# A change to a kernel

A Trainium2 kernel in Tile for eight cores. Each change is traced through the code before it is run; then its result is given, and at the end why.

## The kernel

This version passes the check below. Parts that the changes do not touch are left out, as marked.

~~~python
import concourse.bass as bass
from concourse import mybir
from concourse.libnrt import PhysicalAddress, get_dma_mask_from_physical, logical_to_physical_core_id
BF = mybir.dt.bfloat16
F32 = mybir.dt.float32
ALU = mybir.AluOpType
ACT = mybir.ActivationFunctionType
AX = mybir.AxisListType.X
ET = mybir.EngineType
# ... lines 10 to 23 stand in the diff
        "L0_attn_Wo": (None, ALL),
        "L0_ffn_w_fc": (ALL, None),
        "L0_ffn_w_proj": (None, ALL),
    }
def flat(ap):
    return ap.rearrange("p a b -> p (a b)")
class Group:
    def __init__(self, tag, shape, dt, closers):
        self.tags = tag if isinstance(tag, tuple) else (tag,)
        self.tag, self.shape, self.dt, self.closers = None, shape, dt, closers
        self.end = 0.0
        self.t = None
class Op:
    __slots__ = ("eng", "dur", "fn", "deps", "rel", "tab", "open", "close", "prio", "start", "end", "lat", "idx", "bias", "npred", "succ", "ready", "stage")
class Planner:
    def __init__(self, bufs):
        self.ops, self.lastw, self.readers, self.bufs, self.stage = [], {}, {}, bufs, ""
    def op(self, eng, dur, fn=None, r=(), w=(), rel=0.0, tab=None, open=None, close=None, lat=0.15, after=(), bias=0.0):
        o = Op()
        o.eng, o.dur, o.fn, o.rel, o.tab, o.open, o.close, o.lat = eng, dur, fn, rel, tab, open, close, lat
        deps = set(after)
        for k in r:
            if k in self.lastw:
                deps.add(self.lastw[k])
            self.readers.setdefault(k, []).append(o)
        for k in w:
            deps.update(self.readers.pop(k, ()))
            if k in self.lastw:
                deps.add(self.lastw[k])
            self.lastw[k] = o
        deps.discard(o)
        o.deps, o.idx, o.start, o.bias, o.stage = deps, len(self.ops), None, bias, self.stage
        self.ops.append(o)
        return o
    def plan(self, bias, switch_cost=1.3, slack=0.05):
# ... lines 59 to 67 left out
        free, atab, opened = {}, None, {}
# ... lines 69 to 73 left out
        while left:
            best = None
            for e, l in avail.items():
# ... lines 77 to 80 left out
                for o in l:
                    t, tag = o.ready, None
                    if o.open is not None:
                        tb = None
                        for tg in o.open.tags:
                            gs = opened.setdefault(tg, [])
# ... lines 87 to 122 left out
            if o.close is not None:
                o.close.closers -= 1
                o.close.end = max(o.close.end, o.end + 0.1)
# ... lines 126 to 129 left out
                q.ready = max(q.ready, o.end + o.lat)
                if q.npred == 0:
                    avail.setdefault(q.eng, []).append(q)
            out.append(o)
        out.sort(key=lambda o: (o.start, o.idx))
        return out
def kernel(tc, ins, outs):
    nc = tc.nc
    out = outs[0]
    pe, dve, act, pool, sp = nc.tensor, nc.vector, nc.scalar, nc.gpsimd, nc.sync
# ... lines 140 to 146 stand in the diff
    identf = T([128, 128], F32, "identf")
    ones = T([128, 1], BF, "ones")
# ... lines 149 to 165 stand in the diff
    ginv = T([128, 2], F32, "ginv")
    rampB = T([4, 4, 128], F32, "rampB")
    w4 = T([4, 128], F32, "w4")
    tdw = T([128, 4], F32, "tdw")
# ... lines 170 to 176 stand in the diff
    x1 = [T([128, 512], F32, f"x1{i}") for i in range(2)]
    P = [T([128, 4, 129], F32, f"P{i}") for i in range(2)]
    d0 = T([128, 512], F32, "d0")
    m1 = T([128, 512], F32, "m1")
    m0 = T([128, 512], F32, "m0")
    d2 = T([128, 512], F32, "d2")
    EB = T([128, 2, 4, 129], BF, "EB")
    EV = T([128, 4, 129], BF, "EV")
    EY = T([128, 4, 128], BF, "EY")
    EQ = T([128, 2, 512], BF, "EQ")
    AB = [T([128, 2, 4, 129], BF, f"AB{i}") for i in range(2)]
    den = T([128, 4, 128], BF, "den")
# ... lines 189 to 227 stand in the diff
        if g.t is None:
            g.t = ps.tile(g.shape, g.dt, name="ps_" + g.tag, tag=g.tag, bufs=BUFS[g.tag])
        return g.t
    def c_ident():
        pool.memset(ident[:], 1.0)
        pool.affine_select(out=ident[:], in_=ident[:], compare_op=ALU.is_equal, fill=0.0, base=0,
                           pattern=[[1, 128]], channel_multiplier=-1)
    def c_idx():
        pool.iota(idx[:, 0:128], pattern=[[1, 128]], base=128, channel_multiplier=-1,
                  allow_small_or_imprecise_dtypes=True)
        pool.iota(idx[:, 128:256], pattern=[[1, 128]], base=0, channel_multiplier=-1,
                  allow_small_or_imprecise_dtypes=True)
    def c_tri():
        pool.memset(tri, 1.0)
        pool.affine_select(out=tri, in_=tri, compare_op=ALU.is_ge, fill=0.0, base=0,
# ... lines 243 to 252 left out
    def c_dve():
        dve.memset(ones[:], 1.0)
        dve.memset(sqs[:], 0.0)
        dve.memset(onesf, 1.0)
        dve.memset(nhalf[:], -0.5)
        dve.memset(pmc[:, 0:1], CLIP)
        dve.memset(pmc[:, 1:2], -CLIP)
    op("G", 0.4, c_ident, w=["ident"], rel=1.3)
    op("G", 0.4, c_idx, w=["d2"], rel=1.3)
    op("G", 0.4, c_identf, w=["identf"], rel=1.3)
    op("G", 0.4, c_tri, w=["sq0"], rel=1.3)
    op("G", 0.5, c_ramp, w=["ramp"], rel=1.3)
    op("V", 0.5, c_dve, w=["ones", "m1", "nhalf", "pmc", "sqs"])
    op("V", 0.14, lambda: dve.tensor_scalar(idx[:, 128:256], idx[:, 128:256], 0.0, None, ALU.max), r=["d2"], w=["d2"])
    def c_mem0():
        pool.memset(P[0][:, :, 0:1], NEG)
        pool.memset(EB[:, :, :, 0:1], 0.0)
# ... lines 270 to 276 stand in the diff
    def ld(eng, t, w, key, o, i):
        def f():
            with nc.allow_non_contiguous_dma(reason="small parameter vectors"):
# ... lines 280 to 290 stand in the diff
        op("X", 0.0, lambda: cc.wait_inc(cc.sems[i], 16, acquire=[dst]), r=["dma" + name], w=["ev" + name])
    def prep_rows(raw, key, on_act=False):
        g = group("w", [128, 512], BF)
        def f():
            t = opened(g)
            for c in range(4):
                pe.transpose(t[:, c * 128 : (c + 1) * 128], raw[:, c * 128 : (c + 1) * 128], ident[:])
        op("P", 0.3, f, r=[key, "ident"], w=[key + "t"], open=g)
        if on_act:
# ... lines 300 to 317 stand in the diff
            t = opened(g)
            for e in range(2):
                for b in range(4):
                    pe.transpose(t[:, e * 512 + b * 128 : e * 512 + (b + 1) * 128], raw4[:, b, e * 128 : (e + 1) * 128], ident[:])
        def cp():
            for e in range(2):
                dve.tensor_scalar(rawf[:, e * 512 : (e + 1) * 512], g.t[:, e * 512 : (e + 1) * 512],
                                  nw[:, e : e + 1], None, ALU.mult)
        op("P", 0.6, f, r=key + ["ident"], w=[key[0] + "t"], open=g)
        if scaled:
            op("V", 0.8, cp, r=[key[0] + "t", "nw"], w=key, close=g)
# ... lines 329 to 389 stand in the diff
       r=["evgam", "m1"], w=["gg"], open=gg)
    def f_gam():
        dve.tensor_reduce(gsc[:], gg.t[:].rearrange("p a b -> p b a"), AX, ALU.add)
        dve.tensor_scalar(gsc[:], gsc[:], 1.0 / (2048 * 512), None, ALU.mult)
        dve.tensor_scalar(ginv[:], gsc[:], 1e-6, None, ALU.add)
        dve.reciprocal(ginv[:], ginv[:])
    op("V", 0.8, f_gam, r=["gg"], w=["gsc", "ginv"], close=gg)
    for j, (keys, parts) in enumerate(((("fcr0", "fcr1"), [fcraw[:, 0, :], fcraw[:, 1, :]]),
                                       (("pjr", "pjr"), [pjraw[:, 0:512], pjraw[:, 512:1024]]))):
        for k, raw in zip(keys, parts):
            def f_tern(raw=raw, j=j):
                dve.tensor_scalar(m0[:], raw, ginv[:, j : j + 1], 1.0, ALU.mult, ALU.min)
                dve.tensor_scalar(m0[:], m0[:], -1.0, MAGIC, ALU.max, ALU.add)
                dve.tensor_scalar(raw, m0[:], MAGIC, None, ALU.subtract)
# ... lines 404 to 418 stand in the diff
    op("V", 0.2, f_td, r=["tdw", "tub"], w=["tdw128", "cwu"])
    op("G", 0.5, c_mem0, w=["P0c", "EBc", "EVc"], rel=6.0)
    def chunk(n, t, j):
        pl.stage = f"c{n}{t}"
# ... lines 423 to 456 stand in the diff
            for a2 in range(2 if t else 1):
                nh = 2 if t else 4
                g = group("s", [128, nh, t + 1, 128])
                si = nsd[0] % 3
                nsd[0] += 1
                h0 = hh + 2 * a2
                sd = sdb[si][:].rearrange("p (a n m) -> p a n m", a=nh, n=t + 1)
                def f_s(g=g, h0=h0, nh=nh):
                    s = opened(g)
                    for a in range(nh):
# ... lines 467 to 517 stand in the diff
        op("V", 0.6, lambda: dve.bn_stats(st1[t][:], X[:]), r=[f"x1{t}"], w=[f"st1{t}"])
        def f_mv():
            dve.bn_aggr(mv1[t][:], st1[t][:])
            dve.tensor_scalar(rs1[t][:], mv1[t][:, 1:2], 1e-5, None, ALU.add)
        op("V", 0.3, f_mv, r=[f"st1{t}"], w=[f"mv1{t}", f"rs1{t}"])
        op("G", 0.5, lambda: pool.tensor_tensor(rs1[t][:], rs1[t][:], nhalf[:, 0:1], ALU.pow), r=[f"rs1{t}"], w=[f"rs1{t}"])
        op("V", 0.46, lambda: dve.tensor_scalar(X[:], X[:], mv1[t][:, 0:1], rs1[t][:], ALU.subtract, ALU.mult),
           r=[f"rs1{t}", f"mv1{t}"], w=[f"x1{t}"])
    def wkv(t):
        pl.stage = f"wkv{t}"
        X = x1[t]
        gk = group("k", [128, 4, 128])
        gu = group("u", [128, 512], closers=2)
        Pt, ABt = P[t], AB[t]
        prev = Pt[:, :, 0:128]
        vs = vT[:, :, t * 128 : (t + 1) * 128]
# ... lines 534 to 543 left out
            op("G", 0.2, lambda: pool.tensor_tensor(Pt[:, :, 0:1], P[0][:, :, 128:129], tdw128[:].unsqueeze(2), ALU.add),
               r=["P0", "P0_0", "P0_1", "P0_2", "tdw128"], w=["P1c"])
# ... lines 546 to 550 left out
            op("V", 0.38, lambda c=c: dve.tensor_tensor_scan(Pt[:, c, 1:129], zero_bc, gk.t[:, c, :], Pt[:, c, 0:1], ALU.add, ALU.max),
               r=[f"kp{t}", f"P{t}c", "zero"], w=[f"P{t}"] if c == 3 else [f"P{t}_{c}"])
        op("V", 0.6, lambda: dve.tensor_tensor(f4(d0[:]), prev, gk.t[:], ALU.subtract),
           r=[f"P{t}", f"P{t}_0", f"P{t}_1", f"P{t}_2", f"P{t}c", f"kp{t}"], w=["d0"], close=gk)
# ... lines 555 to 559 left out
            op("V", 0.34, lambda: dve.tensor_scalar(m1[:], d0[:], -1.0, 0.0, ALU.mult, ALU.min), r=["d0"], w=["m1"])
            op("V", 0.34, lambda: dve.tensor_scalar(m0[:], d0[:], 0.0, None, ALU.min), r=["d0"], w=["m0"])
        op("G", 1.2, lambda: pool.tensor_tensor(f4(d2[:]), f4(d0[:]), cwu[:].unsqueeze(2).to_broadcast([128, 4, 128]), ALU.add),
           r=["d0", "cwu"], w=["d2"])
# ... lines 564 to 569 left out
        op("V", 0.34, lambda: dve.tensor_tensor(EV[:, :, 1:129], EB[:, 1, :, 1:129], vs, ALU.mult), r=["EB1", "vT"], w=["EV"])
        op("G", 1.1, lambda: pool.tensor_tensor(f4(EQ[:, 0, :]), f4(EQ[:, 1, :]), vs, ALU.mult), r=["EQ1", "vT"], w=["EQ0"])
        op("V", 1.12, lambda: dve.tensor_tensor_scan(flat(ABt[:, 1]), flat(EB[:, 0]), flat(EB[:, 1]), 0.0, ALU.mult, ALU.add),
           r=["EB0", "EB1", "EBc"], w=[f"AB1{t}"])
        op("V", 1.12, lambda: dve.tensor_tensor_scan(flat(ABt[:, 0]), flat(EB[:, 0]), flat(EV[:]), 0.0, ALU.mult, ALU.add),
           r=["EB0", "EV", "EBc", "EVc"], w=[f"AB0{t}"])
        op("V", 0.34, lambda: dve.tensor_tensor(den[:], EY[:], ABt[:, 1, :, 0:128], ALU.mult), r=["EY", f"AB1{t}"], w=["den"])
        op("V", 0.34, lambda: dve.tensor_tensor(den[:], den[:], f4(EQ[:, 1, :]), ALU.add), r=["EQ1"], w=["den"])
        op("A", 0.52, lambda: act.activation(d0[:], flat(den[:]), ACT.Ln), r=["den"], w=["d0"], tab="nle", lat=0.25)
        op("A", 0.52, lambda: act.activation(flat(den[:]), d0[:], ACT.Exp, scale=-1.0), r=["d0"], w=["den"], tab="nle", lat=0.25)
        op("V", 0.34, lambda: dve.tensor_tensor(EY[:], EY[:], ABt[:, 0, :, 0:128], ALU.mult), r=[f"AB0{t}"], w=["EY"])
        op("V", 0.34, lambda: dve.tensor_tensor(EY[:], EY[:], f4(EQ[:, 0, :]), ALU.add), r=["EQ0"], w=["EY"])
        op("V", 0.34, lambda: dve.tensor_tensor(EY[:], EY[:], den[:], ALU.mult), r=["den"], w=["EY"])
        def f_y():
            for c in range(4):
                pe.matmul(gu.t[:, c * 128 : (c + 1) * 128], lhsT=EY[:, c, :], rhs=ident[:], start=False, stop=(c == 3))
        op("P", 0.27, f_y, r=["EY", "ident"], w=[f"u{t}"])
        return gu
# ... lines 588 to 616 stand in the diff
            for b in range(4):
                pe.matmul(p[:, b * 128 : (b + 1) * 128], lhsT=la["sw4"][:, b : b + 1].to_broadcast([128, 128]), rhs=identf[:],
                          start=True, stop=True)
        op("P", 1.05, f, r=["sw4", "identf"], w=["swp"], open=g)
        op("A", 0.5, lambda: act.activation(la["swb"][:], g.t[:], ACT.Copy, scale=-1.0), r=["swp"], w=["swb"], close=g)
    def ln2(t, gu):
# ... lines 623 to 629 stand in the diff
        def f_ve():
            dve.tensor_scalar(S(2), S(1), 1e-5, None, ALU.add)
            dve.tensor_scalar(S(3), S(1), 1.0 + 1e-6, 1e-11, ALU.mult, ALU.add)
        op("V", 0.14, f_ve, r=[K("mv")], w=[K("ve")])
        op("G", 0.66, lambda: pool.tensor_tensor(S(2, 4), S(2, 4), nhalf[:], ALU.pow), w=[K("ve")])
        op("V", 0.46, lambda: dve.tensor_scalar(la["junk"][:], la["xb", t][:], 0.0, None, ALU.add, ALU.min, accum_out=S(7)),
           r=[K("xb")], w=[K("mn"), "junk"])
        op("V", 0.2, lambda: dve.tensor_reduce(S(8), S(6, 8), AX, ALU.max, apply_absolute_value=True), r=[K("mx"), K("mn")], w=[K("gam")])
        op("V", 0.2, lambda: dve.tensor_scalar(S(9, 11), pmc[:], S(8), None, ALU.mult), r=[K("gam"), "pmc"], w=[K("hl")])
        op("V", 0.33, lambda: dve.tensor_scalar(la["xb", t][:], la["xb", t][:], S(9), S(10), ALU.min, ALU.max), r=[K("hl")], w=[K("xb")])
        g = group("w", [128, 512], BF)
        def f():
            p = opened(g)
            for c in range(4):
                pe.transpose(p[:, c * 128 : (c + 1) * 128], la["xb", t][:, c * 128 : (c + 1) * 128], ident[:])
        op("P", 0.27, f, r=[K("xb")], w=[K("xp")], open=g)
        op("V", 0.33, lambda: dve.tensor_copy(la["x2T", t][:], g.t[:]), r=[K("xp")], w=[K("x2T")], close=g)
# ... lines 647 to 653 left out
    def ffn(t):
        pl.stage = f"fc{t}"
        S = lambda a, b=None: la["sm", t][:, a : (b or a + 1)]
        K = lambda n: f"{n}_{t}"
        H = lambda q: la["h", t][:, q * 512 : (q + 1) * 512]
        sth = lambda: la["sth", t]
        ext = lambda: la["ext", t]
# ... lines 661 to 663 left out
            def f(g=g, e=e, rg=rg):
                p = opened(g)
                for c in range(4):
                    pe.matmul(p[:], lhsT=la["x2T", t][:, c * 128 : (c + 1) * 128],
                              rhs=ev_fc[:, 4 * rg : 4 * rg + 4, e * 512 + c * 128 : e * 512 + (c + 1) * 128],
                              start=(c == 0), stop=(c == 3))
# ... lines 670 to 672 left out
            op("V", 0.34, lambda q=q: dve.tensor_scalar(la["junk"][:], H(q), 0.0, None, ALU.add, ALU.max, accum_out=ext()[:, 0, q : q + 1]),
               r=[K(f"h{q}")], w=[K(f"ex{q}"), "junk"], lat=0.05)
            op("V", 0.34, lambda q=q: dve.tensor_scalar(la["junk"][:], H(q), 0.0, None, ALU.add, ALU.min, accum_out=ext()[:, 1, q : q + 1]),
               r=[K(f"h{q}")], w=[K(f"en{q}"), "junk"], lat=0.05)
# ... lines 677 to 681 left out
        pl.stage = f"pj{t}"
# ... lines 683 to 689 left out
        for q in range(4):
            op("V", 0.33, lambda q=q: dve.tensor_scalar(H(q), H(q), S(13), S(14), ALU.min, ALU.max), r=[K("hh")], w=[K(f"h{q}")])
            g = group("w", [128, 512], BF)
            def f(g=g, q=q):
                p = opened(g)
                for c in range(4):
                    pe.transpose(p[:, c * 128 : (c + 1) * 128], H(q)[:, c * 128 : (c + 1) * 128], ident[:])
            op("P", 0.27, f, r=[K(f"h{q}")], w=[K(f"tp{q}")], open=g)
            hT = lambda q=q: flat(la["hT", t][:, 4 * q : 4 * q + 4, :])
            if q % 2 == 0 and t:
                op("V", 0.33, lambda g=g, hT=hT: dve.tensor_copy(hT(), g.t[:]), r=[K(f"tp{q}")], w=[K(f"hT{q}")], close=g)
# ... lines 701 to 703 left out
            def f(q=q):
                p = opened(ga)
                for k in range(4 * q, 4 * q + 4):
                    e, r = k // 8, k % 8
                    pe.matmul(p[:], lhsT=la["hT", t][:, k, :], rhs=ev_pj[:, r, e * 512 : (e + 1) * 512], start=(k == 0), stop=(k == 15))
            op("P", 1.05, f, r=[K(f"hT{q}"), "evpj"], w=[K("pj")], open=ga if q == 0 else None)
        def f_rh():
# ... lines 711 to 713 left out
            pool.tensor_tensor(S(16), S(16), nhalf[:, 0:1], ALU.pow)
            pool.tensor_tensor(S(16), S(16), gsc[:, 1:2], ALU.mult)
            pool.tensor_tensor(S(17), S(11), S(16), ALU.mult)
        op("V", 0.1, lambda: dve.tensor_reduce(S(16), sth()[:, 1, :], AX, ALU.add), r=[K(f"hq{q}") for q in range(4)], w=[K("rh")])
        op("G", 1.5, f_rh, r=[K("mh")], w=[K("rh")])
        op("V", 0.66, lambda: dve.scalar_tensor_tensor(la["x2", t][:], la["swb"][:], S(17), la["x2", t][:], ALU.mult, ALU.add),
           r=[K("rh"), "swb"], w=[K("x2")])
        u3 = lambda: la["u3", t][:]
        op("V", 0.66, lambda: dve.scalar_tensor_tensor(u3(), ga.t[:], S(16), la["x2", t][:], ALU.mult, ALU.add),
           r=[K("pj"), K("x2"), K("rh")], w=[K("u3")], close=ga)
        op("V", 0.6, lambda: dve.bn_stats(la["st", t][:, 6:12], u3()), r=[K("u3")], w=[K("st3")])
        def f_mv():
            dve.bn_aggr(S(18, 20), la["st", t][:, 6:12])
            dve.tensor_scalar(S(20), S(19), 1e-5, None, ALU.add)
        op("V", 0.3, f_mv, r=[K("st3")], w=[K("mv3")])
        op("G", 0.5, lambda: pool.tensor_tensor(S(20), S(20), nhalf[:, 0:1], ALU.pow), w=[K("mv3")])
        op("V", 0.46, lambda: dve.tensor_scalar(la["osb", t][:], u3(), S(18), S(20), ALU.subtract, ALU.mult), r=[K("mv3"), K("u3")], w=[K("osb")])
# ... lines 731 to 761 stand in the diff
    ln2(1, gu1)
    ffn(1)
    plan = pl.plan(BIAS)
    warm, end = {}, 0.0
    s_ops = [o for o in plan if o.open is not None and o.open.tag == "s"]
    for o in plan:
        if o.eng == "P":
            if o.start < s_ops[0].start:
                warm[o.idx] = max(0, int((o.start - max(end, 3.6)) * 0.9 / 0.43))
            elif end > s_ops[-1].end + 1.0:
                warm[o.idx] = int((o.start - end) * WARM / 0.26)
            end = o.end
    with tc.manual_schedule(engines={ET.PE, ET.DVE, ET.Activation, ET.SP, ET.Pool}):
        tab = None
        for o in plan:
            if o.eng == "A" and o.tab and o.tab != tab:
                tab = o.tab
                act.preload_act_table_set(TABLES[tab])
            if o.eng == "P":
                for _ in range(warm.get(o.idx, 0)):
                    t = ps.tile([128, 512], F32, name="ps_warm", tag="s", bufs=BUFS["s"])
                    pe.matmul(t[:], lhsT=ident[:], rhs=sqs[:], start=True, stop=True)
# ... lines 784 to 790 stand in the diff
~~~

## The check

Each version is built for the chip and then run in the instruction-level simulator with its race detector on. The run must end, and the outputs must be finite and agree with the reference within bounds. A version can fail by a data race, a semaphore race, a deadlock, NaN or inf, wrong values, a read of memory that it has not written, or a refusal by the build. The simulator fills memory that was never written with NaN and refuses most reads of bytes that still belong to an earlier tile. Tile gives a tile its slot at its first write; tiles of one tag take their slots in the order in which the code first writes them, while other ready work may be reordered; a deadlock over slots is found when the kernel is built.

## Change 1, to the kernel above

~~~diff
--- before.py
+++ after.py
@@ -10,14 +10,14 @@
 ALL = ("core_a", "core_b", "hbm")
 NEG = -1e38
 WARM = 0.6
-BIAS = {'cq11': -1.9, 'wkv1': 0.7, 'ck10': 6.6, 'cv01': -27.3, 'attn0': 11.4, 'cq00': 0.1, 'fc0': -1.1, 'cg10': 15.7, 'cv11': 1.1, 'cg01': -2.4, 'cv10': 2.1, 'ln20': 17.6, 'cq10': -7.9, 'ck01': 7.7, 'cq01': 14.4, 'wop': -6.7, 'ck00': 0.6, 'wo0': 8.1, 'wo1': -0.9, 'cg11': 1.6}
+BIAS = {}
 MAGIC = 12582912.0
 CLIP = (128.0 - 1e-6) / 128.0
 TABLES = {"nle": "natural_log_exp_and_others", "silu": "silu_and_others", "gelu": "gelu_and_others"}
 def input_shard_spec():
     return {
-        "x": (ALL, None, None),
         "ctx_2048": (ALL, None, None),
+        "L0_attn_slope_rate": (ALL, None, None),
         "L0_attn_Wqkv": (ALL, None),
         "L0_attn_Wg": (ALL, None),
         "L0_attn_norm_w": (ALL,),
@@ -140,7 +140,6 @@
     groups = [list(range(8))]
     keep = tc.alloc_tile_pool(name="keep", bufs=1, side="left")
     ps = tc.alloc_tile_pool(name="ps", bufs=1, space=bass.MemoryType.PSUM)
-    fr = tc.alloc_tile_pool(name="fr", bufs=1, side="right")
     def T(shape, dt, name, p=keep):
         return p.tile(shape, dt, name=name)
     ident = T([128, 128], BF, "ident")
@@ -149,17 +148,17 @@
     nhalf = T([128, 2], F32, "nhalf")
     pmc = T([128, 2], F32, "pmc")
     xt = T([128, 2, 512], BF, "xt")
-    xT = T([128, 4, 256], BF, "xT")
+    xT = T([128, 4, 2, 8, 128], BF, "xT")
     vT = T([128, 4, 256], BF, "vT")
     qT = T([128, 16, 256], BF, "qT")
     kT = T([128, 16, 256], BF, "kT")
     vv = T([128, 2, 16, 128], BF, "vv")
-    GT = T([128, 2, 16, 128], BF, "GT")
-    ev_g = [T([128, 8, 512], BF, f"evg{i}") for i in range(2)]
+    pay = [[T([128, 8, 130], BF, f"pay{t}{e}") for e in range(2)] for t in range(2)]
+    rec = [T([128, 2, 8, 130], BF, f"rec{t}") for t in range(2)]
     ev_wo = T([128, 8, 1024], BF, "evwo")
     ev_fc = T([128, 8, 1024], BF, "evfc")
     ev_pj = T([128, 8, 1028], BF, "evpj")
-    D = T([128, 16, 2, 128], BF, "D")
+    D = T([128, 2, 2, 128], BF, "D")
     gam_all = T([128, 8, 2], F32, "gam_all")
     gam_mine = T([128, 2], F32, "gam_mine")
     gsc = T([128, 2], F32, "gsc")
@@ -170,7 +169,6 @@
     tdw128 = T([128, 4], F32, "tdw128")
     cwu = T([128, 4], F32, "cwu")
     sq = [T([128, 512], BF, f"sq{i}") for i in range(2)]
-    sqa = T([128, 512], F32, "sqa")
     sqs = T([128, 512], BF, "sqs")
     sdb = [T([128, 512], BF, f"sd{i}") for i in range(3)]
     rm = [T([128, 1], F32, f"rm{i}") for i in range(2)]
@@ -189,39 +187,51 @@
     st1 = [T([128, 6], F32, f"st1{i}") for i in range(2)]
     mv1 = [T([128, 2], F32, f"mv1{i}") for i in range(2)]
     rs1 = [T([128, 1], F32, f"rs1{i}") for i in range(2)]
-    ev_qkv = [T([128, 8, 512], BF, f"evf{i}", fr) for i in range(6)]
-    wr = [T([128, 2, 512], BF, f"wr{i}", fr) for i in range(3)]
-    fcraw = T([128, 2, 512], BF, "fcraw", fr)
-    pjraw = T([128, 1028], BF, "pjraw", fr)
-    nwb = T([128, 2], BF, "nwb", fr)
-    nw = T([128, 2], F32, "nw", fr)
-    slb = T([128, 16], BF, "slb", fr)
-    nsl = T([128, 16], F32, "nsl", fr)
-    tdb = T([128, 4], BF, "tdb", fr)
-    td4 = T([4, 128], BF, "td4", fr)
-    tub = T([128, 4], BF, "tub", fr)
+    la = {}
+    for t in range(2):
+        for nm, shape, dt in (("osb", [128, 512], BF), ("ov", [128, 7, 512], BF), ("xb", [128, 512], BF),
+                              ("x2T", [128, 512], BF), ("x2", [128, 512], F32), ("h", [128, 2048], BF),
+                              ("hT", [128, 16, 128], BF), ("u3", [128, 512], F32), ("sth", [128, 2, 4], F32),
+                              ("ext", [128, 2, 4], F32), ("sm", [128, 24], F32), ("st", [128, 12], F32)):
+            la[nm, t] = T(shape, dt, f"{nm}{t}")
+    for nm, shape, dt in (("junk", [128, 512], BF), ("junka", [128, 512], BF), ("sw4", [128, 4], F32), ("swb", [128, 512], F32)):
+        la[nm] = T(shape, dt, nm)
+    fcraw = T([128, 2, 512], BF, "fcraw")
+    pjraw = T([128, 1028], BF, "pjraw")
+    nwb = T([128, 2], BF, "nwb")
+    nw = T([128, 2], F32, "nw")
+    slb = T([128, 2], BF, "slb")
+    nsl = T([128, 2], F32, "nsl")
+    tdb = T([128, 4], BF, "tdb")
+    td4 = T([4, 128], BF, "td4")
+    tub = T([128, 4], BF, "tub")
+    as_bf = lambda t: t[:].bitcast(BF)
+    halves = lambda a: [a[:, 0:512], a[:, 512:1024]]
+    hT1 = flat(la["hT", 1][:])
+    wraw = [hT1[:, i * 512 : (i + 1) * 512] for i in range(4)] + halves(as_bf(la["x2", 1])) + halves(as_bf(la["u3", 1]))
+    woraw, ctxraw = as_bf(la["x2", 0]), as_bf(la["u3", 0])
+    xraw = [[la["h", 0][:, 0:1024], la["h", 0][:, 1024:2048], flat(la["hT", 0][:])[:, 0:1024], flat(la["hT", 0][:])[:, 1024:2048]],
+            [la["h", 1][:, 0:1024], la["h", 1][:, 1024:2048], as_bf(x1[0]), as_bf(x1[1])]]
+    xkey = [[["h0_0", "h1_0"], ["h2_0", "h3_0"], ["hT0_0", "hT1_0"], ["hT2_0", "hT3_0"]],
+            [["h0_1", "h1_1"], ["h2_1", "h3_1"], ["x10"], ["x11"]]]
     tri = sq[0][:, 0:128]
     idx = d2
     onesf = m1[:, 0:128]
     pj4 = pjraw[:, 0:1024].rearrange("p (b c) -> p b c", b=4)
-    wo4 = flat(wr[0][:]).rearrange("p (b c) -> p b c", b=4)
-    ctx = wr[2]
+    wo4 = woraw.rearrange("p (b c) -> p b c", b=4)
     wq, wg = ins["L0_attn_Wqkv"], ins["L0_attn_Wg"]
-    pieces = [("q0", wq, 0, wr[0][:, 0, :]), ("k0", wq, 1, wr[0][:, 1, :]), ("v0", wq, 2, wr[1][:, 0, :]),
-              ("g0", wg, 0, wr[1][:, 1, :]), ("q1", wq, 3, wr[2][:, 0, :]), ("k1", wq, 4, wr[2][:, 1, :]),
-              ("v1", wq, 5, wr[1][:, 0, :]), ("g1", wg, 1, wr[1][:, 1, :])]
-    rawkey = {"q0": "wr00", "k0": "wr01", "v0": "wr10", "g0": "wr11", "q1": "wr20", "k1": "wr21", "v1": "wr10", "g1": "wr11"}
-    ev = dict(q0=ev_qkv[0], k0=ev_qkv[1], v0=ev_qkv[2], q1=ev_qkv[3], k1=ev_qkv[4], v1=ev_qkv[5], g0=ev_g[0], g1=ev_g[1])
+    pieces = [("q0", wq, 0), ("k0", wq, 1), ("v0", wq, 2), ("g0", wg, 0),
+              ("q1", wq, 3), ("k1", wq, 4), ("v1", wq, 5), ("g1", wg, 1)]
+    W = {p[0]: wraw[i] for i, p in enumerate(pieces)}
     cc_cm = tc.collective(
         replica_groups=groups,
-        shared_outs=[e[:] for e in ev_qkv + ev_g + [ev_wo, ev_fc, ev_pj]] + [gam_all[:]],
-        sems=12,
+        shared_outs=[e[:] for e in [ev_wo, ev_fc, ev_pj] + rec + [la["ov", t] for t in range(2)]] + [gam_all[:]],
+        sems=10,
     )
     cc = cc_cm.__enter__()
     BUFS = {"w": 3, "s": 2, "k": 1, "u": 1, "a": 1}
     pl = Planner(BUFS)
     op = pl.op
-    la = {}
     def group(tag, shape, dt=F32, closers=1):
         return Group(tag, shape, dt, closers)
     def opened(g):
@@ -270,7 +280,7 @@
         pool.memset(EV[:, :, 0:1], 0.0)
     def load(eng, fn, t, w, key, rel=0.5):
         isp = eng is sp
-        op("SP" if isp else "A", 0.38 if isp else 0.1, fn, w=[key + "_i"] + list(w) + (["sp_order"] if isp else []),
+        op("SP" if isp else "A", 0.38 if isp else 0.1, fn, w=[key + "_i"] + list(w) + (["sp_order"] if isp else ["act_order"]),
            rel=rel if isp else 0.95, lat=0.0)
         op("X", 0.9, None, r=[key + "_i"], w=[key + "_x"], lat=0.0)
         op("DMA", t, None, r=[key + "_x"], w=list(w) + [key + "_d"], lat=0.7)
@@ -280,11 +290,15 @@
                 eng.dma_start(out=o, in_=i)
         return load(eng, f, t, w, key)
     def ldw(i):
-        n, src, b, raw = pieces[i]
-        ld(sp, 0.4, [rawkey[n]], n, raw, src[b * 128 : (b + 1) * 128, :])
+        n, src, b = pieces[i]
+        ld(sp, 0.4, ["W" + n], n, W[n], src[b * 128 : (b + 1) * 128, :])
+    def ldx(t, i):
+        ld(act, 0.75, xkey[t][i], f"xr{t}{i}", xraw[t][i].rearrange("p (b c) -> p b c", b=2),
+           ins["x"][2 * i : 2 * i + 2, t * 128 : (t + 1) * 128, :].rearrange("b p c -> p b c"))
     lanes = []
-    def send(name, i, dst, src, keys, t):
-        o = op("G", 0.08, lambda: cc.remote_dma_broadcast_einops(dst, src, remote_sem=cc.sems[i], repeat="R p f -> S p R f"),
+    def send(name, i, dst, src, keys, t, **how):
+        how = how or {"repeat": "R p f -> S p R f"}
+        o = op("G", 0.08, lambda: cc.remote_dma_broadcast_einops(dst, src, remote_sem=cc.sems[i], **how),
                r=keys, w=["snd" + name], lat=0.5, after=[lanes[-4]] if len(lanes) >= 4 else [])
         x = op("DMA", t, None, r=["snd" + name] + keys, w=["dma" + name], lat=0.5)
         lanes.append(x)
@@ -300,18 +314,28 @@
             op("A", 0.48, lambda: act.activation(raw, g.t[:], ACT.Copy), r=[key + "t"], w=[key], close=g)
         else:
             op("V", 0.33, lambda: dve.tensor_copy(raw, g.t[:]), r=[key + "t"], w=[key], close=g)
-    def prep_x(src, key, dst, dkey, on_act=False):
+    def prep_ctx():
         g = group("w", [128, 4, 256], BF)
+        src = ctxraw.rearrange("p (t c) -> p t c", t=2)
         def f():
             t = opened(g)
             for c in range(4):
                 for tt in range(2):
                     pe.transpose(t[:, c, tt * 128 : (tt + 1) * 128], src[:, tt, c * 128 : (c + 1) * 128], ident[:])
-        op("P", 0.6, f, r=[key, "ident"], w=[key + "t"], open=g)
-        if on_act:
-            op("A", 0.75, lambda: act.activation(dst[:], g.t[:], ACT.Copy), r=[key + "t"], w=[dkey], close=g)
+        op("P", 0.6, f, r=["u3_0", "ident"], w=["ctxt"], open=g)
+        op("A", 0.75, lambda: act.activation(vT[:], g.t[:], ACT.Copy), r=["ctxt"], w=["vT"], close=g)
+    def prep_x(t, i):
+        g = group(("w", "a", "u", "k"), [128, 4, 2, 128], BF)
+        def f():
+            p = opened(g)
+            for c in range(4):
+                for b in range(2):
+                    pe.transpose(p[:, c, b, :], xraw[t][i][:, b * 512 + c * 128 : b * 512 + (c + 1) * 128], ident[:])
+        op("P", 0.55, f, r=xkey[t][i] + ["ident"], w=[f"xt{t}{i}"], open=g)
+        if i % 2:
+            op("A", 0.9, lambda: act.activation(xT[:, :, t, 2 * i : 2 * i + 2, :], g.t[:], ACT.Copy), r=[f"xt{t}{i}"], w=[f"xT{t}{i}"], close=g)
         else:
-            op("V", 0.6, lambda: dve.tensor_copy(dst[:], g.t[:]), r=[key + "t"], w=[dkey], close=g)
+            op("V", 0.6, lambda: dve.tensor_copy(xT[:, :, t, 2 * i : 2 * i + 2, :], g.t[:]), r=[f"xt{t}{i}"], w=[f"xT{t}{i}"], close=g)
     def prep_cols(raw4, rawf, key, scaled):
         g = group("w", [128, 1024], BF)
         def f():
@@ -329,61 +353,63 @@
         else:
             op("A", 0.75, lambda: act.activation(rawf, g.t[:], ACT.Copy), r=[key[0] + "t"], w=key, close=g)
     ldw(0)
-    ld(act, 0.8, ["xt"], "x", xt[:], ins["x"][0].rearrange("(t p) c -> p t c", p=128))
-    ld(sp, 0.1, ["slb"], "slb", slb[:], ins["L0_attn_slope_rate"].rearrange("h a b -> (a b) h").to_broadcast([128, 16]))
+    ldx(0, 0)
+    ldx(0, 1)
     ldw(1)
+    ldw(2)
+    ldw(3)
+    ldx(0, 2)
+    ldx(0, 3)
+    ld(sp, 0.1, ["slb"], "slb", slb[:], ins["L0_attn_slope_rate"].rearrange("h a b -> (a b) h").to_broadcast([128, 2]))
     ld(sp, 0.1, ["tdb"], "tdb", tdb[:], ins["L0_xattn_time_decay"].rearrange("(c p) -> p c", p=128))
     ld(sp, 0.05, ["td4"], "td4", td4[:], ins["L0_xattn_time_decay"].rearrange("(c p) -> c p", p=128))
-    ldw(2)
-    prep_rows(pieces[0][3], "wr00")
-    def prep_send(i):
-        n, _, _, raw = pieces[i]
-        send(n, i, ev[n][:], raw, [rawkey[n]], 2.95)
-    prep_send(0)
-    op("V", 0.08, lambda: dve.tensor_scalar(nsl[:], slb[:], -1.0, None, ALU.mult), r=["slb"], w=["nsl"])
-    prep_x(xt, "xt", xT, "xT")
-    ld(sp, 0.1, ["nwb"], "nw", nwb[:], ins["L0_attn_norm_w"].rearrange("(e p) -> p e", p=128))
-    ld(sp, 0.2, ["tub"], "tu", tub[:], ins["L0_xattn_time_first"].rearrange("(c p) -> p c", p=128))
-    ldw(3)
     ldw(4)
     ldw(5)
+    ldw(6)
+    ldw(7)
+    ld(sp, 0.1, ["nwb"], "nw", nwb[:], ins["L0_attn_norm_w"].rearrange("(e p) -> p e", p=128))
+    ld(sp, 0.8, ["x2_0"], "wo", wo4, ins["L0_attn_Wo"].rearrange("(b p) c -> p b c", p=128))
     ld(sp, 0.8, ["fcr0", "fcr1"], "fc", fcraw[:], ins["L0_ffn_w_fc"].rearrange("(e p) c -> p e c", p=128))
     ld(sp, 0.8, ["pjr"], "pj", pj4, ins["L0_ffn_w_proj"].rearrange("(b p) c -> p b c", p=128))
-    for i in range(1, 6):
-        prep_rows(pieces[i][3], rawkey[pieces[i][0]])
-        prep_send(i)
+    for i in range(4):
+        ldx(1, i)
+    ld(sp, 0.2, ["tub"], "tu", tub[:], ins["L0_xattn_time_first"].rearrange("(c p) -> p c", p=128))
+    ld(sp, 0.8, ["u3_0"], "ctx", ctxraw.rearrange("p (t c) -> p t c", t=2), ins["ctx_2048"][0].rearrange("(t p) c -> p t c", p=128))
+    def f_own():
+        pid = sp.partition_id()
+        sp.dma_start(out=xt[:], in_=ins["x"][bass.ds(pid, 1), :, :].rearrange("o (t p) c -> p (o t) c", p=128))
+    load(sp, f_own, 0.8, ["xt"], "x")
+    for i, (n, _, _) in enumerate(pieces):
+        prep_rows(W[n], "W" + n)
+        if i == 0:
+            prep_x(0, 0)
+            prep_x(0, 1)
+        elif i == 3:
+            prep_x(0, 2)
+            prep_x(0, 3)
+    for i in range(4):
+        prep_x(1, i)
+    op("V", 0.08, lambda: dve.tensor_scalar(nsl[:], slb[:], -1.0, None, ALU.mult), r=["slb"], w=["nsl"])
     op("A", 0.1, lambda: act.activation(tdw[:], tdb[:], ACT.Exp), r=["tdb"], w=["tdw", "texp"], tab="nle")
     op("A", 0.2, lambda: act.activation(w4[:], td4[:], ACT.Exp), r=["td4"], w=["w4", "texp"], tab="nle")
-    for e, (tmp, tkeys) in enumerate(((GT, [f"g0{t}{j}" for t in range(2) for j in range(2)]),
-                                      (vv, [f"v0{t}{j}" for t in range(2) for j in range(2)]))):
-        arg = tmp[:].rearrange("p t h m -> p (t h m)").bitcast(F32).rearrange("p (h c) -> p h c", h=8)
-        for r in range(8):
-            op("V", 0.26, lambda r=r, e=e, arg=arg: dve.tensor_scalar(arg[:, r, :], idx[:, 0:256], nsl[:, 2 * r + e : 2 * r + e + 1], None, ALU.mult),
-               r=["d2", "nsl"], w=[f"Da{e}{r}"])
-        op("A", 1.2, lambda e=e, arg=arg: act.activation(D[:, 8 * e : 8 * e + 8, :, :].rearrange("p h k m -> p h (k m)"), arg, ACT.Exp),
-           r=[f"Da{e}{r}" for r in range(8)] + ["texp"], w=[f"Dr{e}"] + tkeys, tab="nle")
     for e in range(2):
-        op("V", 0.6, lambda e=e: dve.tensor_tensor(D[:, 8 * e : 8 * e + 8, 1, :], D[:, 8 * e : 8 * e + 8, 1, :],
-                                                   tri.unsqueeze(1).to_broadcast([128, 8, 128]), ALU.mult),
-           r=[f"Dr{e}", "sq0"], w=[f"D{e}"])
+        op("V", 0.26, lambda e=e: dve.tensor_scalar(d0[:, 256 * e : 256 * e + 256], idx[:, 0:256], nsl[:, e : e + 1], None, ALU.mult),
+           r=["d2", "nsl"], w=[f"Da{e}", "d0"])
+    op("A", 0.5, lambda: act.activation(D[:].rearrange("p h k m -> p (h k m)"), d0[:], ACT.Exp),
+       r=["Da0", "Da1", "d0", "texp"], w=["Dr"], tab="nle")
+    op("V", 0.2, lambda: dve.tensor_tensor(D[:, :, 1, :], D[:, :, 1, :], tri.unsqueeze(1).to_broadcast([128, 2, 128]), ALU.mult),
+       r=["Dr", "sq0"], w=["D"])
     pl.stage = "gam"
     op("V", 1.14, lambda: dve.tensor_reduce(gam_mine[:, 0:1], flat(fcraw[:]), AX, ALU.add, apply_absolute_value=True),
        r=["fcr0", "fcr1"], w=["gm"])
     op("V", 1.14, lambda: dve.tensor_reduce(gam_mine[:, 1:2], pjraw[:, 0:1024], AX, ALU.add, apply_absolute_value=True),
        r=["pjr"], w=["gm"])
-    send("gam", 8, gam_all[:], gam_mine[:], ["gm"], 0.1)
+    send("gam", 4, gam_all[:], gam_mine[:], ["gm"], 0.1)
     pl.stage = ""
-    ld(sp, 0.8, ["wr00", "wr01"], "wo", wo4, ins["L0_attn_Wo"].rearrange("(b p) c -> p b c", p=128))
-    ldw(6)
-    ldw(7)
-    for i in (6, 7):
-        prep_rows(pieces[i][3], rawkey[pieces[i][0]])
-        prep_send(i)
     pl.stage = "wop"
     op("V", 0.07, lambda: dve.tensor_scalar(nw[:], nwb[:], 0.5, None, ALU.mult), r=["nwb"], w=["nw"])
-    prep_cols(wo4, flat(wr[0][:]), ["wr00", "wr01"], True)
-    send("wo", 9, ev_wo[:], flat(wr[0][:]), ["wr00", "wr01"], 5.9)
-    ld(sp, 0.8, ["wr20", "wr21"], "ctx", ctx[:], ins["ctx_2048"][0].rearrange("(t p) c -> p t c", p=128))
+    prep_cols(wo4, woraw, ["x2_0"], True)
+    send("wo", 5, ev_wo[:], woraw, ["x2_0"], 5.9)
     pl.stage = "tern"
     gg = group("w", [128, 8, 2])
     op("P", 0.2, lambda: pe.matmul(flat(opened(gg)[:]), lhsT=onesf, rhs=flat(gam_all[:]), start=True, stop=True),
@@ -404,15 +430,15 @@
             op("V", 1.2, f_tern, r=["ginv"], w=[k, "m0"])
     for e in range(2):
         prep_rows(fcraw[:, e, :], f"fcr{e}", True)
-    send("fc", 10, ev_fc[:], flat(fcraw[:]), ["fcr0", "fcr1"], 5.9)
+    send("fc", 6, ev_fc[:], flat(fcraw[:]), ["fcr0", "fcr1"], 5.9)
     def f_rows():
         with nc.allow_low_precision("sums of at most 256 ternary values are exact in bf16"):
             dve.tensor_reduce(pjraw[:, 1024:1028], pj4, AX, ALU.add)
     op("V", 1.14, f_rows, r=["pjr"], w=["pjs"])
     prep_cols(pj4, pjraw[:, 0:1024], ["pjr"], False)
-    send("pj", 11, ev_pj[:], pjraw[:], ["pjr", "pjs"], 5.9)
+    send("pj", 7, ev_pj[:], pjraw[:], ["pjr", "pjs"], 5.9)
     pl.stage = "ctx"
-    prep_x(ctx, "wr20", vT, "vT", True)
+    prep_ctx()
     def f_td():
         dve.tensor_scalar(tdw128[:], tdw[:], -128.0, None, ALU.mult)
         dve.tensor_tensor(cwu[:], tdw[:], tub[:], ALU.subtract)
@@ -423,34 +449,35 @@
         kind, e = n[0], int(n[1])
         ts = slice(t * 128, (t + 1) * 128)
         hh = e * 8 + 4 * j
-        g = group(("w", "a", "u", "k") if e == 0 else "w", [128, 4, 128])
-        src = ev[n]
+        g = group(("w", "a", "u", "k") if t == 0 else "w", [128, 4, 128])
+        wt = W[n]
         def f():
             p = opened(g)
             if kind == "v":
-                for c in range(4):
-                    pe.matmul(p[:], lhsT=xT[:, c, ts], rhs=src[:, 4 * j : 4 * j + 4, c * 128 : (c + 1) * 128],
-                              start=(c == 0), stop=(c == 3))
-            else:
                 for a in range(4):
                     for c in range(4):
-                        pe.matmul(p[:, a, :], lhsT=src[:, 4 * j + a, c * 128 : (c + 1) * 128],
-                                  rhs=xT[:, c, ts], start=(c == 0), stop=(c == 3))
+                        pe.matmul(p[:, a, :], lhsT=xT[:, c, t, 4 * j + a, :], rhs=wt[:, c * 128 : (c + 1) * 128],
+                                  start=(c == 0), stop=(c == 3))
+            else:
+                for c in range(4):
+                    pe.matmul(p[:], lhsT=wt[:, c * 128 : (c + 1) * 128], rhs=xT[:, c, t, 4 * j : 4 * j + 4, :],
+                              start=(c == 0), stop=(c == 3))
         def ev_f():
             p = g.t
             if kind == "g":
-                act.activation(GT[:, t, hh : hh + 4, :], p[:], ACT.Tanh, scale=0.5)
+                act.activation(pay[t][e][:, 4 * j : 4 * j + 4, 0:128], p[:], ACT.Tanh, scale=0.5)
             else:
                 dst = {"q": qT[:, hh : hh + 4, ts], "k": kT[:, hh : hh + 4, ts], "v": vv[:, t, hh : hh + 4, :]}[kind]
                 act.activation(dst, p[:], ACT.Silu)
-        op("P", 1.05, f, r=["ev" + n, "xT"], w=[f"pc{n}{t}{j}"], open=g)
+        op("P", 1.05, f, r=["W" + n, f"xT{t}{2 * j}", f"xT{t}{2 * j + 1}"], w=[f"pc{n}{t}{j}"], open=g)
         op("A", 0.5, ev_f, r=[f"pc{n}{t}{j}"], w=[f"{n}{t}{j}"], close=g, tab="silu")
     nsd = [0]
-    def attn(t):
-        pl.stage = f"attn{t}"
+    def attn(t, e):
+        pl.stage = f"attn{t}{e}"
         ts = slice(t * 128, (t + 1) * 128)
-        for c4 in range(4):
-            e, j = c4 // 2, c4 % 2
+        gss = group("w", [128, 8], closers=1)
+        P_ = pay[t][e]
+        for j in range(2):
             hh = e * 8 + 4 * j
             go = group("w", [128, 4, 128], closers=2)
             qk = [f"g{e}{t}{j}", f"q{e}{t}{j}"] + [f"k{e}{n}{j}" for n in range(t + 1)]
@@ -467,51 +494,51 @@
                         for n in range(t + 1):
                             pe.matmul(s[:, a, n, :], lhsT=kT[:, h0 + a, n * 128 : (n + 1) * 128], rhs=qT[:, h0 + a, ts],
                                       start=True, stop=True)
-                def f_d(g=g, h0=h0, nh=nh, sd=sd):
-                    dh = D[:, h0 : h0 + nh, :, :] if t else D[:, h0 : h0 + nh, 1:2, :]
-                    dve.tensor_tensor(sd, g.t[:], dh, ALU.mult)
+                def f_d(g=g, nh=nh, sd=sd):
+                    if t:
+                        dve.tensor_tensor(sd, g.t[:], D[:, e].unsqueeze(1).to_broadcast([128, nh, 2, 128]), ALU.mult)
+                    else:
+                        dve.tensor_tensor(sd[:, :, 0, :], g.t[:, :, 0, :], D[:, e, 1:2, :].to_broadcast([128, nh, 128]), ALU.mult)
                 def f_av(h0=h0, nh=nh, sd=sd, a2=a2, go=go):
                     o = opened(go)
                     for a in range(nh):
                         for n in range(t + 1):
                             pe.matmul(o[:, 2 * a2 + a, :], lhsT=vv[:, n, h0 + a, :], rhs=sd[:, a, n, :],
                                       start=(n == 0), stop=(n == t))
-                key = f"{t}{c4}{a2}"
+                key = f"{t}{e}{j}{a2}"
                 op("P", 0.27, f_s, r=qk, w=["s" + key, "s_order"], open=g)
-                op("V", 0.6, f_d, r=["s" + key, f"D{e}"], w=[f"sd{si}"], close=g)
-                op("P", 0.27, f_av, r=[f"sd{si}"] + [f"v{e}{n}{j}" for n in range(t + 1)], w=[f"o{t}{c4}"],
+                op("V", 0.6, f_d, r=["s" + key, "D"], w=[f"sd{si}"], close=g)
+                op("P", 0.27, f_av, r=[f"sd{si}"] + [f"v{e}{n}{j}" for n in range(t + 1)], w=[f"o{t}{e}{j}"],
                    open=go if a2 == 0 else None)
-            s2 = c4 % 2
-            op("A", 0.48, lambda go=go, s2=s2: act.activation(sq[s2][:], flat(go.t[:]), ACT.Square),
-               r=[f"o{t}{c4}"], w=[f"sq{s2}"], close=go)
-            gs = GT[:, t, hh : hh + 4, :]
-            op("V", 0.6, lambda go=go, gs=gs: dve.scalar_tensor_tensor(flat(gs), flat(gs), 1.0, flat(go.t[:]), ALU.add, ALU.mult),
-               r=[f"o{t}{c4}", f"g{e}{t}{j}"], w=[f"G{t}{c4}"], close=go)
-            if c4 == 1:
-                op("G", 1.15, lambda: pool.tensor_tensor(sqa[:], sq[0][:], sq[1][:], ALU.add), r=["sq0", "sq1"], w=["sqa"])
-            elif c4 == 2:
-                op("G", 1.2, lambda: pool.tensor_tensor(sqa[:], sqa[:], sq[0][:], ALU.add), r=["sq0", "sqa"], w=["sqa"])
-            elif c4 == 3:
-                op("G", 1.2, lambda: pool.tensor_tensor(sqs[:], sqa[:], sq[1][:], ALU.add), r=["sq1", "sqa"], w=["sqs"])
-        g = group("w", [128, 1])
-        def f_ss():
-            p = opened(g)
-            for a in range(4):
-                pe.matmul(p[:], lhsT=sqs[:, a * 128 : (a + 1) * 128], rhs=ones[:], start=(a == 0), stop=(a == 3))
-        op("P", 0.3, f_ss, r=["sqs", "ones"], w=[f"ss{t}"], open=g)
-        op("V", 0.07, lambda: dve.tensor_scalar(rm[t][:], g.t[:], 1.0 / 2048, 1.1920929e-07, ALU.mult, ALU.add),
-           r=[f"ss{t}"], w=[f"rm{t}"], close=g)
-        op("G", 0.5, lambda: pool.tensor_tensor(rm[t][:], rm[t][:], nhalf[:, 0:1], ALU.pow), r=[f"rm{t}", "nhalf"], w=[f"rm{t}"])
+            op("A", 0.48, lambda go=go, j=j: act.activation(sq[j][:], flat(go.t[:]), ACT.Square),
+               r=[f"o{t}{e}{j}"], w=[f"sq{j}"], close=go)
+            gs = P_[:, 4 * j : 4 * j + 4, 0:128]
+            op("V", 0.6, lambda go=go, gs=gs: dve.scalar_tensor_tensor(gs, gs, 1.0, go.t[:], ALU.add, ALU.mult),
+               r=[f"o{t}{e}{j}", f"g{e}{t}{j}"], w=[f"pay{t}{e}{j}"], close=go)
+            def f_ss(j=j):
+                p = opened(gss)
+                for a in range(4):
+                    pe.matmul(p[:, 4 * j + a : 4 * j + a + 1], lhsT=sq[j][:, a * 128 : (a + 1) * 128], rhs=ones[:], start=True, stop=True)
+            op("P", 0.3, f_ss, r=[f"sq{j}", "ones"], w=[f"ss{t}{e}"], open=gss if j == 0 else None)
+        op("V", 0.1, lambda: dve.tensor_copy(P_[:].rearrange("p b f -> p (b f)").bitcast(F32).rearrange("p (b f) -> p b f", b=8)[:, :, 64], gss.t[:]),
+           r=[f"ss{t}{e}"], w=[f"pays{t}{e}"], close=gss)
+        send(f"a{t}{e}", 2 * t + e, rec[t][:, e], P_[:], [f"pay{t}{e}0", f"pay{t}{e}1", f"pays{t}{e}"], 1.6, rearrange="R p S f -> S p R f")
     def wo_ln1(t):
         pl.stage = f"wo{t}"
+        def f_rm():
+            v = rec[t][:].rearrange("p e r f -> p (e r f)").bitcast(F32).rearrange("p (s f) -> p s f", f=65)
+            dve.tensor_reduce(rm[t][:], v[:, :, 64], AX, ALU.add)
+            dve.tensor_scalar(rm[t][:], rm[t][:], 1.0 / 2048, 1.1920929e-07, ALU.mult, ALU.add)
+        op("V", 0.15, f_rm, r=[f"eva{t}0", f"eva{t}1"], w=[f"rm{t}"])
+        op("G", 0.5, lambda: pool.tensor_tensor(rm[t][:], rm[t][:], nhalf[:, 0:1], ALU.pow), r=["nhalf"], w=[f"rm{t}"])
         g = group("a", [128, 512])
         for c4 in range(4):
             def f(c4=c4):
                 p = opened(g)
                 for h in range(4 * c4, 4 * c4 + 4):
                     e, r = h // 8, h % 8
-                    pe.matmul(p[:], lhsT=GT[:, t, h, :], rhs=ev_wo[:, r, e * 512 : (e + 1) * 512], start=(h == 0), stop=(h == 15))
-            op("P", 1.05, f, r=["evwo", f"G{t}{c4}"], w=[f"wo{t}"], open=g if c4 == 0 else None)
+                    pe.matmul(p[:], lhsT=rec[t][:, e, r, 0:128], rhs=ev_wo[:, r, e * 512 : (e + 1) * 512], start=(h == 0), stop=(h == 15))
+            op("P", 1.05, f, r=["evwo", f"eva{t}{c4 // 2}"], w=[f"wo{t}"], open=g if c4 == 0 else None)
         X = x1[t]
         op("V", 0.66, lambda: dve.scalar_tensor_tensor(X[:], g.t[:], rm[t][:], xt[:, t, :], ALU.mult, ALU.add),
            r=[f"wo{t}", f"rm{t}", "xt"], w=[f"x1{t}"], close=g)
@@ -588,29 +615,10 @@
     zero = T([128, 1], F32, "zero")
     zero_bc = zero[:].to_broadcast([128, 128])
     op("V", 0.06, lambda: dve.memset(zero[:], 0.0), w=["zero"])
-    cc2 = {}
-    def f_switch():
-        cc_cm.__exit__(None, None, None)
-        fr.release()
-        p = tc.alloc_tile_pool(name="la", bufs=1, side="right", reuse_waits="tile")
-        la["pool"] = p
-        for t in range(2):
-            for nm, shape, dt in (("osb", [128, 512], BF), ("ov", [128, 7, 512], BF), ("xb", [128, 512], BF),
-                                  ("x2T", [128, 512], BF), ("x2", [128, 512], F32), ("h", [128, 2048], BF),
-                                  ("hT", [128, 16, 128], BF), ("u3", [128, 512], F32), ("sth", [128, 2, 4], F32),
-                                  ("ext", [128, 2, 4], F32), ("sm", [128, 24], F32), ("st", [128, 12], F32)):
-                la[nm, t] = p.tile(shape, dt, name=f"{nm}{t}")
-        for nm, shape, dt in (("junk", [128, 512], BF), ("junka", [128, 512], BF), ("sw4", [128, 4], F32), ("swb", [128, 512], F32)):
-            la[nm] = p.tile(shape, dt, name=nm)
-        cm = tc.collective(replica_groups=groups, shared_outs=[la["ov", t][:] for t in range(2)], sems=2)
-        cc2["cm"] = cm
-        cc2["h"] = cm.__enter__()
-    def post_switch():
-        pl.stage = 'sw'
-        op("X", 0.0, f_switch, r=["evgam", "evwo", "evfc", "evpj"],
-           w=[k for k in list(pl.readers) + list(pl.lastw) if k.startswith(("wr", "fcr", "pjr", "pjs", "nwb", "nw", "slb", "nsl", "tdb", "td4", "tub", "evq", "evk", "evv", "evg"))] + ["LA"])
+    def swsums():
+        pl.stage = "sw"
         op("V", 0.1, lambda: dve.tensor_reduce(la["sw4"][:], ev_pj[:, :, 1024:1028].rearrange("p r b -> p b r"), AX, ALU.add),
-           r=["LA", "evpj"], w=["sw4"])
+           r=["evpj"], w=["sw4"])
         g = group("w", [128, 512])
         def f():
             p = opened(g)
@@ -623,7 +631,7 @@
         pl.stage = f"ln2{t}"
         S = lambda a, b=None: la["sm", t][:, a : (b or a + 1)]
         K = lambda n: f"{n}_{t}"
-        op("V", 0.6, lambda: dve.bn_stats(la["st", t][:, 0:6], gu.t[:]), r=["LA", f"u{t}"], w=[K("st")])
+        op("V", 0.6, lambda: dve.bn_stats(la["st", t][:, 0:6], gu.t[:]), r=[f"u{t}"], w=[K("st")])
         op("V", 0.2, lambda: dve.bn_aggr(S(0, 2), la["st", t][:, 0:6]), r=[K("st")], w=[K("mv")])
         op("V", 0.66, lambda: dve.tensor_scalar(la["xb", t][:], gu.t[:], S(0), None, ALU.subtract, ALU.max, accum_out=S(6)),
            r=[K("mv")], w=[K("xb"), K("mx")], close=gu)
@@ -731,31 +739,34 @@
         if t == 0:
             op("G", 0.4, lambda: f_out(0, [ET.Pool]), r=[K("osb")], w=[K("ov")], lat=4.5)
     def f_out(t, engines):
-        h = cc2["h"]
+        h = cc
         rows = lambda u, lo, hi: out[lo:hi, u * 128 : (u + 1) * 128, :].rearrange("b p f -> p b f")
         for arm in tc.SwitchCoreId(engines, n=512):
             rank = arm.logical % 8
             if rank:
                 to = PhysicalAddress.from_phys(logical_to_physical_core_id(arm.logical - rank, arm.node_id_4), node_id=arm.node_id_4)
-                h.remote_dma(la["ov", t][:, rank - 1, :], la["osb", t][:], remote_sem=h.sems[t], pid=to.pnc, routing_id=to.rid,
+                h.remote_dma(la["ov", t][:, rank - 1, :], la["osb", t][:], remote_sem=h.sems[8 + t], pid=to.pnc, routing_id=to.rid,
                              dma_engine_mask=get_dma_mask_from_physical(arm.pa.phys, to.phys))
             elif t == 0:
                 h.wait_entry_barrier(synchronizes=[la["ov", 0][:]])
             else:
                 for u in range(2):
-                    h.wait_inc(h.sems[u], 80, acquire=[la["ov", u][:]])
+                    h.wait_inc(h.sems[8 + u], 80, acquire=[la["ov", u][:]])
                     sp.dma_start(out=rows(u, 0, 1), in_=la["osb", u][:].unsqueeze(1))
                     sp.dma_start(out=rows(u, 1, 8), in_=la["ov", u][:])
-    for n, _, _, _ in pieces:
-        for t in range(2):
+    for t in range(2):
+        for e in range(2):
             for j in range(2):
-                chunk(n, t, j)
-    attn(0)
+                for n in "qkvg":
+                    chunk(n + str(e), t, j)
+    attn(0, 0)
+    attn(0, 1)
+    swsums()
     wo_ln1(0)
     gu0 = wkv(0)
-    attn(1)
+    attn(1, 0)
+    attn(1, 1)
     wo_ln1(1)
-    post_switch()
     ln2(0, gu0)
     gu1 = wkv(1)
     ffn(0)
@@ -784,7 +795,6 @@
             if o.fn is not None:
                 o.fn()
     f_out(1, [ET.Pool, ET.SP])
-    cc2["cm"].__exit__(None, None, None)
-    la["pool"].release()
+    cc_cm.__exit__(None, None, None)
     ps.release()
     keep.release()
~~~

### Trace

1. The diff, hunk by hunk.
 - `BIAS = {}`. `x` leaves the shard spec and `L0_attn_slope_rate` enters it.
 - Pool `fr` goes; its surviving tiles and the `la` tiles move to `keep`.
 - `xT` becomes [128,4,2,8,128]. `GT`, `ev_g`, `ev_qkv`, `sqa` go. `pay` (4 tiles) and `rec` (2 tiles) arrive. `D` shrinks to [128,2,2,128].
 - Raw weights, x, ctx and Wo are staged in aliases of `hT`, `x2`, `u3`, `h`, `x1`.
 - One collective with `sems=10`; `send` gains `**how`; ACT loads gain `act_order`.
 - `prep_x`, `prep_ctx`, `f_own`, decay building, `chunk`, `attn`, `wo_ln1` are rewritten. `f_switch` goes, and `f_out` uses `cc`, sems 8 and 9.

2. Space, in bytes per partition.
 - Before the `la` tiles: ident 256, identf 512, xt 2048, xT 4·2·8·128·2 = 16384, vT 2048, qT+kT+vv 24576, pay 8320, rec 8320, ev_wo+ev_fc+ev_pj 49216, D 1024, rampB 2048, w4 512, sq+sqs+sdb 6144, x1 4096, P 4128, d0/m1/m0/d2 8192, EB 2064, EV 1032, EY 1024, EQ 2048, AB 4128, den 1024: 149144.
 - `la` per t: 1024+7168+1024+1024+2048+4096+4096+2048+208 = 22736, doubled 45472. Shared `la` tiles 4112. fcraw+pjraw+td4 4360. Small tiles about 900.
 - Total about 203,990. The Trainium skill's SBUF page gives about 208 KiB usable, 212,992 bytes. It fits with about 9,000 to spare.

3. Does the work split match the heads? Formerly head index `8e+r` took slope column `2*r+e` and piece e of core r. Sharding 16 slopes over eight cores gives core r slopes 2r and 2r+1, so `nsl[:, e:e+1]` is right. Index `hh+a` is now head e, batch 4j+a. `slb` [128,2] matches the two-slope shard.

4. Staging x. For i=0, `ins["x"][0:2, t*128:...]` becomes [128,2,512] in a 1024-element bf16 alias; i=3 takes batches 6:8. `prep_x` fills [128,4,2,128] bf16, 2048 bytes, one bank. It copies to `xT[:, :, t, 2*i:2*i+2, :]`, so i=0..3 and t=0,1 cover all of `xT`. Chunk j reads batches 4j..4j+3 and names `xT{t}{2j}` and `xT{t}{2j+1}`, their writers.

5. Chunks. For q, `lhsT=wt` is [feature, outdim] and rhs is [feature,4,128], so N=512, one bank. For v, each a finishes c=0..3 before the next a starts. Does `start` on a=1 damage a=0? The Trainium skill's PSUM page says it clears bits over the bank and not data, and a=0 is already complete. No loss.

6. Aliases. Could a staged buffer be overwritten too early?
 - Keys `h0_0`, `hT0_0`, `x10`, `x2_0`, `u3_0` equal the later writers' keys, so the planner orders those.
 - `Wq0` lies in `hT,1` under a different key. Its later writer, `hT` in `ffn(1)`, depends through `wkv(1)` and `wo_ln1(1)` on both `eva1e`. Those follow `attn(1,0)` and `attn(1,1)`, which need every q, k, v, g chunk that last reads W.
 - `x2,1` and `u3,1` hold q1..g1. `u3,1` is written in `ffn(1)`, which is covered. The first `x2` write is left out, so its place is not settled by a quoted line; the printed `ffn` update is late.
 - Tile tracks the actual tile accesses too. No ordering gap is visible.

7. Decay. `d0[:, 256e:256e+256]` is written for e=0,1, then a [128,512] Exp goes into `D` viewed as [128,512]. The two orders agree as (h k m). The triangle multiplies k=1 with [128,2,128] operands, and `tri` in `sq0` is ordered by key before the first Square. For t=1 the product is [128,2,2,128] against `D[:, e]` broadcast; for t=0 it is [128,4,128]. Only one DVE operand is in PSUM.

8. Payload. `pay` records are 130 bf16, or 65 fp32. Elements 0..127 come from Tanh and then the gating op. The fp32 word 64 comes from `gss.t` [128,8]. All bytes are written before `send`, whose keys name both halves and `pays`. Each `f_ss` matmul writes its own column with `start=True`; j=1 clears bits, but j=0's data remains for the copy. The partition there is the token, as the receiver needs.

9. Exchange. `"R p S f -> S p R f"` sends batch S's record to core S at slot R. `rec[t][:, e]` and `P_[:]` are both [128,8,130]. `f_rm` views 2·8·130 bf16 as 16×65 fp32 and sums word 64 over 16 heads, then divides by 2048. Projection h reads `rec[t][:, h//8, h%8, 0:128]`; c4=0 waits on `eva{t}0`, c4=3 on `eva{t}1`. Each destination still gets eight contributions, so the wait of 16 is consistent if rearrange counts as repeat does. The body of that call is not printed.

10. Own rows. `f_own` selects `ins["x"]` by `sp.partition_id()`, giving [128,2,512] for `xt`. It must equal the rank in the collective, and `arm.logical % 8` is the comparable number. No printed line contradicts it.

11. Semaphores. Indices 0..3 are payloads, 4 gam, 5 wo, 6 fc, 7 pj, 8 and 9 results; ten are allocated and no index is shared. `send` waits for the fourth earlier lane: a00 after gam, a11 after pj, and none of those needs a payload. All cores send i before waiting on i, so no cycle across cores. Rank 0 calls `wait_entry_barrier` on `cc`, which already carried sends; whether a repeat is benign is not printed.

12. PSUM slots. Can three `gss` hold all three `w` slots while each needs another `go`? The `sdb` rotation is 0,1,2,0 for t=0, then 1,2,0,... for t=1. The first t=1 product reuses slot 1, so it waits for the `f_av` that opens go(0,0,1). `gss(1,0)` therefore cannot open before that. The same reuse at slot 0 puts go(0,1,1) before `gss(1,1)`. A third slot stays free for `go`; chunk groups always close on ACT.

13. Removed blocks. With no pool switch, `LA` has no remaining reader shown in the new lines. `ov` is shared from the start and aliases nothing, so remote writes to it are safe after entry. `sqs` stays zeroed for the warm matmuls. `cc_cm.__exit__` runs once, after `f_out(1, ...)`, before release.

14. Weighing. No certain fault was met: shapes, keys, semaphores, banks and space close. The riskiest new access is the all-to-all into `rec`, closed by `wait_inc(cc.sems[i], 16, acquire=[dst])` before `f_rm` and the projection. The residual risk lies in the repeated entry barrier, the rearrange count and `partition_id`, all unprinted. The forecast is a pass.

Verdict before the run: it passes the check (chance of passing: 73 in 100).

### Result

The version produced NaN or inf.

~~~text
concourse.bass_interp.WorkerFailure: Worker process crashed during simulation: 1 (exit code 1), 2 (exit code 1), 3 (exit code 1), 4 (exit code 1), 5 (exit code 1), 6 (exit code 1), 7 (exit code 1), 8 (exit code 1)
Worker 1 raised bass_rust.NonfiniteError: pay00_111 has 1 nan elements, 0.006009615384615385%
(The other workers' errors are in this exception's `raised`, and on stderr.)
~~~

## Why change 1 failed

Another version passed the same check. Against the failing version:

~~~diff
--- before.py
+++ after.py
@@ -280,7 +280,7 @@
         pool.memset(EV[:, :, 0:1], 0.0)
     def load(eng, fn, t, w, key, rel=0.5):
         isp = eng is sp
-        op("SP" if isp else "A", 0.38 if isp else 0.1, fn, w=[key + "_i"] + list(w) + (["sp_order"] if isp else ["act_order"]),
+        op("SP" if isp else "A", 0.38 if isp else 0.1, fn, w=[key + "_i"] + list(w) + (["sp_order"] if isp else []),
            rel=rel if isp else 0.95, lat=0.0)
         op("X", 0.9, None, r=[key + "_i"], w=[key + "_x"], lat=0.0)
         op("DMA", t, None, r=[key + "_x"], w=list(w) + [key + "_d"], lat=0.7)
@@ -520,14 +520,16 @@
                 for a in range(4):
                     pe.matmul(p[:, 4 * j + a : 4 * j + a + 1], lhsT=sq[j][:, a * 128 : (a + 1) * 128], rhs=ones[:], start=True, stop=True)
             op("P", 0.3, f_ss, r=[f"sq{j}", "ones"], w=[f"ss{t}{e}"], open=gss if j == 0 else None)
-        op("V", 0.1, lambda: dve.tensor_copy(P_[:].rearrange("p b f -> p (b f)").bitcast(F32).rearrange("p (b f) -> p b f", b=8)[:, :, 64], gss.t[:]),
-           r=[f"ss{t}{e}"], w=[f"pays{t}{e}"], close=gss)
+        def f_pays():
+            dve.tensor_copy(P_[:, :, 128], gss.t[:])
+            dve.tensor_tensor(P_[:, :, 129], gss.t[:], P_[:, :, 128], ALU.subtract)
+        op("V", 0.15, f_pays, r=[f"ss{t}{e}"], w=[f"pays{t}{e}"], close=gss)
         send(f"a{t}{e}", 2 * t + e, rec[t][:, e], P_[:], [f"pay{t}{e}0", f"pay{t}{e}1", f"pays{t}{e}"], 1.6, rearrange="R p S f -> S p R f")
     def wo_ln1(t):
         pl.stage = f"wo{t}"
         def f_rm():
-            v = rec[t][:].rearrange("p e r f -> p (e r f)").bitcast(F32).rearrange("p (s f) -> p s f", f=65)
-            dve.tensor_reduce(rm[t][:], v[:, :, 64], AX, ALU.add)
+            v = rec[t][:].rearrange("p e r f -> p (e r) f")[:, :, 128:130]
+            dve.tensor_reduce(rm[t][:], v, mybir.AxisListType.XY, ALU.add)
             dve.tensor_scalar(rm[t][:], rm[t][:], 1.0 / 2048, 1.1920929e-07, ALU.mult, ALU.add)
         op("V", 0.15, f_rm, r=[f"eva{t}0", f"eva{t}1"], w=[f"rm{t}"])
         op("G", 0.5, lambda: pool.tensor_tensor(rm[t][:], rm[t][:], nhalf[:, 0:1], ALU.pow), r=["nhalf"], w=[f"rm{t}"])
~~~

Each record's sum of squares, one per token and head, is stored as fp32 bits inside a bf16 tile. `tensor_copy` writes `gss.t` through `P_[:]...bitcast(F32)...[:, :, 64]`, so each word fills bf16 elements 128 and 129 of a record. Element 129 or 128, whichever holds the low half, gets 16 arbitrary mantissa bits. If eight of them, where bf16 has its exponent, are all ones and the remaining fraction bits are not all zero, that half reads as a bf16 NaN. With uniform bits that is 127/32768, about 1 in 258, so 1024 words per tile give about four.

The message's 0.006009615% is 1/16640, and 16640 = 128·130: one destination's slice of `pay00`, and the `send` is the only printed access that takes elements 128 and 129 as bf16. The message decides the rule: the simulator refuses a non-finite element by the accessed dtype.

`f_pays` stores the bf16 rounding in 128 and the remainder in 129, and `f_rm` sums both over `128:130` with `XY`. This cures the refusal, as both halves are ordinary finite bf16 numbers, at a small loss of precision. The other hunk drops `act_order`, a planner key that only orders the ACT loads among themselves and changes no stored value.

On a chip only the checker objects: `send` moves bf16 to bf16 without a cast, and the Trainium skill's DMA page makes such a copy a plain memcpy, so `f_rm` would read back the same fp32 bits.

The trace in hindsight. Step 8 went wrong. It noted "65 fp32" and "the fp32 word 64 comes from `gss.t`", asked only whether all bytes were written before `send`, and assumed that written bytes are harmless under either dtype. The printed `pay` declaration is `BF`, and `send` takes `P_[:]` with no bitcast, so the same bytes are read as bf16. Splitting one fp32 value into halves would have shown that the low half can be any pattern, NaN included.

Step 9 saw the second reinterpretation, in `f_rm`, and checked only its shape. Step 14 then put the residual risk in the entry barrier, the rearrange count and `partition_id`.

The count in step 9 holds: eight senders add 2 each, 16 in all. Step 11's finding of no cycle across cores holds too, though its "before waiting on i" reads as if the wait held an engine. By default `wait_inc` executes nothing; later accesses to the buffers in `acquire=` wait. The space sum of step 2 recounts correctly.

To carry over. When a change packs fp32 words into a bf16 tile through `bitcast` and then reads the tile as bf16, as this `send` does, check whether either half can be a NaN pattern under the dtype of every access.
